# A change to a kernel

A Trainium2 kernel in raw Bass. Each change is traced through the code before it is run; then its result is given, and at the end why.

## The inputs

From the reference program:

~~~python
kernel_name = 'mk_decoder_postln_d1_seqx_r4_8337d4'
~~~

The reference program's inputs, by name, type and shape:

~~~text
x: float32 [16, 256, 256]
ctx_1024: float32 [16, 256, 256]
L0_attn_Wk: float32 [256, 256]
L0_attn_Wq: float32 [256, 256]
L0_attn_Wv: float32 [256, 256]
L0_attn_Wo: float32 [256, 256]
L0_attn_bo: float32 [256]
L0_attn_kln_g: float32 [16]
L0_attn_kln_b: float32 [16]
L0_attn_qln_g: float32 [16]
L0_attn_qln_b: float32 [16]
L0_xattn_Wq: float32 [256, 256]
L0_xattn_bq: float32 [256]
L0_xattn_Wk: float32 [256, 256]
L0_xattn_bk: float32 [256]
L0_xattn_Wv: float32 [256, 256]
L0_xattn_bv: float32 [256]
L0_xattn_Wo: float32 [256, 256]
L0_xattn_bo: float32 [256]
L0_ffn_router_w: float32 [8, 256]
L0_ffn_w1: float32 [8, 512, 256]
L0_ffn_b1: float32 [8, 512]
L0_ffn_w2: float32 [8, 256, 512]
L0_ffn_b2: float32 [8, 256]
~~~

## The kernel

This version passes the check below. Parts that the changes do not touch are left out, as marked.

~~~python
from contextlib import ExitStack
from itertools import count as counting
import numpy as np
import concourse.bass as bass
from concourse import mybir
F32 = mybir.dt.float32
BF16 = mybir.dt.bfloat16
I32 = mybir.dt.int32
ALU = mybir.AluOpType
ACT = mybir.ActivationFunctionType
AX = mybir.AxisListType
P = 128
B, T, E, H = 16, 256, 256, 16
D = E // H
NT = T // P
KC = E // P
N = B * T
NE, F, TOPK = 8, 512, 2
FC = F // P
EPS = 1e-5
GRP = 4
NG = H // GRP
PADDED = 32
STRIPS = P // PADDED
MASKED = -1e30
LOWEST = -3e38
MAGIC = 0x5F3759DF - 2 ** 31
REGION = N + P
PADS = NE * REGION
ROW = 272
COL_CW, COL_ID = E, E + NE
TILES = (TOPK * N - P) // P + NE
# ... lines 33 to 38 stand in the diff
SUM_AT, LAY_AT = 2, 3
SCORE_AT, MAXT_AT, EXP_AT, WEIGH_AT = 8, 12, 13, 14
OUT_AT, PROJECT_AT, MOMENTS_AT, ROOT_AT, LN_AT = 18, 19, 21, 23, 24
LOGITS_AT = 25
LATE = BLOCKS - 4
# ... lines 44 to 46 left out
ROUTED = NT * max(BATCHES.values())
# ... lines 48 to 56 left out
MEASURE_AT = {0: 45, 1: 49, 2: 53, 3: 57, 4: 61, 5: 65}
ROOTS_AT = {0: 49, 1: 53, 2: 57, 3: 61, 4: 65}
SCALE_ROWS_AT = {0: 54, 1: 58, 2: 62, 3: 66, 4: 69}
# ... lines 60 to 65 left out
def block_at(q, at):
    n, rest = divmod(q - at, 4)
    return n if rest == 0 and 0 <= n < BLOCKS else None
# ... lines 69 to 75 left out
def crossed(n):
    return n >= B
def ring_places():
    jobs = []
    def place(name, n, only=True):
        if n is not None and only:
            jobs.append((name, n))
    for q in range(QUARTERS):
        r = q % 4
        if r == 0:
            place("maxT", block_at(q, MAXT_AT))
        elif r == 2:
            place("o0", block_at(q, OUT_AT))
        elif r == 3:
            place("onT", block_at(q, PROJECT_AT))
        place("pv", group_at(q, WEIGH_AT))
        if r == 0:
            place("qk0", block_at(q, QK_AT))
            n = block_at(q, LN_AT)
            place("x2T", n, n is not None and crossed(n))
# ... lines 96 to 107 stand in the diff
            place("wo", block_at(q, PROJECT_AT))
            place("rank", routed_at(q, RANK_AT))
        if q == FRONT_TURNED:
            place("table", 0)
    place("table", 1)
    return {job: i for i, job in enumerate(jobs)}
RING = ring_places()
def decoder_block(nc, x, xT, ctxT, wqk_self, wv_self, wo_self, wq_x, wk_x, wv_x, wo_x, bo_self, bo_x,
                  gains, shifts, bq_x, bk_x, bv_x, rope, router, w1, b1, w2, b2, consts, tables, out):
    p_dram = nc.dram_tensor("p_dram", (TOPK * N + 2 * NE * P, E), F32, kind="Internal").ap()
    xs_dram = nc.dram_tensor("xs_dram", (PADS + NE * P, ROW), F32, kind="Internal").ap()
    with ExitStack() as ctx:
        def sb(name, shape, dt=F32):
            return ctx.enter_context(nc.sbuf_tensor(name, shape, dt))
        def sem(name):
            return ctx.enter_context(nc.semaphore(name))
        def sems(name, n):
            return [sem(f"{name}_{p}") for p in range(n)]
        def apart(eng):
            eng.sem_inc(passed, 1)
        ident = sb("ident", [P, P])
        identb = sb("identb", [P, P], BF16)
        strips = sb("strips", [P, STRIPS, P], BF16)
        trib = sb("trib", [P, P], BF16)
        onesb = sb("onesb", [P, P], BF16)
        small = sb("small", [P, 256])
        w_self = sb("w_self", [P, KC * 4 * E])
        w_qk = w_self[:, 0:KC * 2 * E].rearrange("p (c e) -> p c e", c=KC)
        w_v = w_self[:, KC * 2 * E:KC * 3 * E].rearrange("p (c e) -> p c e", c=KC)
        w_o = w_self[:, KC * 3 * E:KC * 4 * E].rearrange("p (c e) -> p c e", c=KC)
        wx_q = sb("wx_q", [P, KC, E])
        wx_k = sb("wx_k", [P, KC, E])
# ... lines 140 to 146 stand in the diff
        cs = sb("cs", [P, 2, NT, 2, D])
        rb = sb("rb", [P, NT, 2 * E])
        rw = sb("rw", [P, KC, NE])
        w2s = sb("w2s", [P, FC, NE, E])
        rows_all = sb("rows_all", [P, N // P, ROW])
# ... lines 152 to 155 left out
        pT = sb("pT", [P, 2, GRP, NT * T])
        vaug = sb("vaug", [P, 4, NT, H, PADDED])
        oT = sb("oT", [P, 2, NG, T])
        qkn = sb("qkn", [P, 2, NT, 2 * E])
        sq = sb("sq", [P, NT, 2 * E])
# ... lines 161 to 167 left out
        part = sb("part", [P, 2, 3, GRP, NG])
# ... lines 169 to 171 left out
        vv = sb("vv", [P, 4 + 64])
# ... lines 173 to 181 left out
        ohb = sb("ohb", [P, ROUTED + 1, NE], BF16)
# ... lines 183 to 190 left out
        zrow = sb("zrow", [P, ROW])
# ... lines 192 to 216 left out
        ye = sq[:].rearrange("p t e -> p (t e)")[:, 0:OUT_BUFFERS * E].rearrange("p (a e) -> p a e", a=OUT_BUFFERS)
# ... lines 218 to 221 left out
        hpre = qkn[:, 0]
        hact = qkn[:, 1]
        def halves(group):
# ... lines 225 to 227 left out
            elif group < 3:
                flat, first = vflat[:, 2 * NT * H * PADDED:], 2
            elif group < 7:
                flat, first = rows_all[:].rearrange("p t e -> p (t e)"), 3
# ... lines 232 to 235 left out
        cst = pflat[:, 0:3 * P].rearrange("p (a t) -> p a t", a=3)
        bqk = spare[:, 0:2 * E].rearrange("p (q e) -> p q e", q=2)
        turned_bias = spare[:, 512:512 + 2 * E].rearrange("p (q e) -> p q e", q=2)
        bv = spare[:, 1024:1024 + E]
        bvT = spare[:, 1280:1280 + E].rearrange("p (c t) -> p c t", c=KC)
        gb = pflat[:, 1536:1536 + 2 * NT * 2 * D].rearrange("p (a t q d) -> p a t q d", a=2, t=NT, q=2)
        gp = pflat[:, 1792:1792 + 4 * P].rearrange("p (j h d) -> p j h d", j=4, d=D)
        wm = pflat[:, 2816:2816 + 64]
        columns4 = pflat[:, 3072:3072 + 4 * P].rearrange("p (j t) -> p j t", j=STRIPS)
        PS = ctx.enter_context(nc.psum_tensor("PS", [P, 4096], F32))
        def bank(k):
            return PS[:, k * 512:(k + 1) * 512]
# ... lines 248 to 258 stand in the diff
        xin_in, xb_in = sems("xin_in", 2), sems("xb_in", 2)
        ring_filled = [sem("ring_filled_0"), sem("ring_filled_1")]
        ring_drained = [sem("ring_drained_0"), sem("ring_drained_1")]
        squared, head_var = sem("squared"), sem("head_var")
        chain_link, scaled = sem("chain_link"), sem("scaled")
        eps_ready, log_ready, seeded = sem("eps_ready"), sem("log_ready"), sem("seeded")
        rope_link, summed, roped = sem("rope_link"), sem("summed"), sem("roped")
        scores_pe, max_a, max_b = sem("scores_pe"), sem("max_a"), sem("max_b")
        combined, max_in = sem("combined"), sems("max_in", NG)
        scoresT_pe, exp_a, exp_b = sem("scoresT_pe"), sem("exp_a"), sem("exp_b")
        masked = sem("masked")
        rec_ready = sem("rec_ready")
        xb_ready, y_link = sem("xb_ready"), sem("y_link")
        shift_ready, row_ready = sem("shift_ready"), sem("row_ready")
        router_link, gap_ready, odds_ready = sem("router_link"), sem("gap_ready"), sem("odds_ready")
        hot_ready, cw_ready, rank_ready = sem("hot_ready"), sem("cw_ready"), sem("rank_ready")
        place_ready, place_link, prob_ready = sem("place_ready"), sem("place_link"), sem("prob_ready")
        scattered_front, scattered_rest = sem("scattered_front"), sem("scattered_rest")
        moe_in, biases_in = sem("moe_in"), sem("biases_in")
        table_link, table_ready = sem("table_link"), sem("table_ready")
        columns_ready, measured = sem("columns_ready"), sem("measured")
        pads_out = sem("pads_out")
        rows_in = sems("rows_in", ROW_BUFFERS)
        w1_in = sems("w1_in", W1_BUFFERS)
        xsT_pe, xsT_ready, h_pe, hpre_ready = sem("xsT_pe"), sem("xsT_ready"), sem("h_pe"), sem("hpre_ready")
        hact_ready, y_pe = sem("hact_ready"), sem("y_pe")
        biased, rowid_ready = sem("biased"), sem("rowid_ready")
        stored = sems("stored", OUT_BUFFERS)
# ... lines 287 to 293 stand in the diff
        pcol = small[:, 16:17]
        idcol = small[:, 17:18]
        jrow = small[:, 32:32 + N // P]
        tri8 = small[:, 128:192].rearrange("p (e f) -> p e f", e=NE)
# ... lines 298 to 302 left out
        def ring_slot(job):
            return bank(6 + RING[job] % 2)
# ... lines 305 to 313 left out
        def await_drained(eng, job):
            eng.wait_ge(drained_by(job), RING[job] // 2 + 1)
        def columns(normed, ended):
            lo = 2 if ended is not None else 4
            hi = 4 + 64 if normed is not None and not crossed(normed) else 4
            return (lo, hi) if hi > lo else None
        def tile_rows(n, t):
            return rows_all[:, (n % B) * NT + t, 0:E]
# ... lines 322 to 351 left out
        def _(sp):
            def load_xin(n):
                if n is None:
                    return
                if n >= 2:
                    await_filled(sp, ("v", n - 2))
                src = (ctxT if crossed(n) else xT).rearrange("(c p) n -> p c n", p=P)
                s = n % B
                sp.dma_start(xin[:, n % 2], src[:, :, s * T:(s + 1) * T]).then_inc(xin_in[n % 2], 16)
            def load_xb(n):
                if n is None or crossed(n):
                    return
                if n >= 2:
                    await_drained(sp, ("wo", n - 2))
                src = x.rearrange("(n p) e -> p n e", p=P)
                sp.dma_start(xb[:, n % 2], src[:, n * NT:(n + 1) * NT, :]).then_inc(xb_in[n % 2], 16)
            def lay_max(n):
                if n is None:
                    return
                await_drained(sp, ("maxT", n))
                for g in range(NG):
                    first = D if g < 2 else 0
                    sp.dma_start(qkT[first:P:PADDED, n % 3, 0, g], nmaxT[g:H:NG, :]).then_inc(max_in[g], 16)
            def lay_pads(n):
                first = 2 * (n - 2)
                if n == 2:
                    sp.wait_ge(zrow_ready, 1)
                for k in range(first, first + 2):
                    if not 0 <= k < PADS // (CHUNKS * P):
                        continue
                    dst = xs_dram[k * CHUNKS * P:(k + 1) * CHUNKS * P, :].rearrange("(a p) w -> p a w", p=P)
                    sp.dma_start(dst, zrow[:].unsqueeze(1).to_broadcast([P, CHUNKS, ROW])).then_inc(pads_out, 16)
                if n == 2:
                    dst = xs_dram[PADS:PADS + NE * P, :].rearrange("(a p) w -> p a w", p=P)
                    sp.dma_start(dst, zrow[:].unsqueeze(1).to_broadcast([P, NE, ROW])).then_inc(pads_out, 16)
            def load_first(j):
                if j >= TILES:
                    return
                e = expert_of(sp, j)
                if j == 2:
                    sp.wait_ge(scoresT_pe, NG * (BLOCKS - 2))
                if j >= W1_BUFFERS:
                    sp.wait_ge(h_pe, j - W1_BUFFERS + 1)
                sp.dma_start(w1_buffer(j), w1[:, :, bass.ds(e, 1), :].rearrange("p c o f -> p c (o f)")
                             ).then_inc(w1_in[j % W1_BUFFERS], 16)
            def load_rows(j):
                if j >= TILES:
                    return
                if j == FRONT:
                    sp.wait_ge(scattered_rest, 16 * TOPK * (N - FRONT_TOKENS) // P)
                await_table(sp, j)
                start = sp.value_load(table_of(j)[:, 1, j:j + 1], min_val=0, max_val=PADS + NE * P - P)
                if j >= ROW_BUFFERS:
# ... lines 405 to 414 stand in the diff
                             (wx_v[:], wv_x), (wx_o[:], wo_x), (bo[:, 1], bo_x), (bqk[:, 0], bq_x),
                             (bqk[:, 1], bk_x), (bv, bv_x), (cs[:], rope), (rw[:], router)):
                sp.dma_start(dst, src).then_inc(late_in, 16)
            for q in range(QUARTERS):
                lay_max(block_at(q, MAXT_AT))
                n = block_at(q, V_AT - 7)
                if n is not None and n >= 2:
                    load_xin(n)
# ... lines 423 to 426 left out
                if q == TILES_AT - 2:
                    await_filled(sp, ("pv", (BLOCKS - 3, NG - 1)))
                    sp.wait_ge(pads_out, PADS_DONE)
                    sp.wait_ge(scattered_front, 16 * TOPK * (FRONT_TOKENS // P))
# ... lines 431 to 434 left out
                if n == B + 3:
                    await_filled(sp, ("wo", B - 1))
                    sp.dma_start(b2s, b2).then_inc(biases_in, 16)
                if n == B - 2:
                    for c in range(FC):
                        src = b1[0:1, :, c * P:(c + 1) * P].rearrange("o e (p u) -> p e (o u)", u=1)
                        sp.dma_start(b1T[:, :, c:c + 1], src, allow_slow_non_contiguous=True
                                     ).then_inc(biases_in, 16)
            def fetch_group(group):
                if group == 0:
                    await_filled(sp, ("pv", (BLOCKS - 1, NG - 1)))
                for o in range(OUT_BUFFERS):
                    sp.wait_ge(stored[o], 16 * stored_by(DONE_BY[group], o))
                n, r0 = NORM_GROUPS[group], P * sum(NORM_GROUPS[:group])
                src = p_dram[0:TOPK * N, :].rearrange("(k n) e -> k n e", k=TOPK)[:, r0:r0 + n * P, :]
# ... lines 450 to 452 left out
            def send_group(group):
                n, r0 = NORM_GROUPS[group], P * sum(NORM_GROUPS[:group])
                sp.wait_ge(normed, group + 1)
# ... lines 456 to 472 left out
            sp.wait_ge(out_done, 16 * GROUPS)
        @block.tensor
        def _(pe):
            def score(u):
# ... lines 477 to 480 left out
                if g == 0:
                    await_drained(pe, ("qT", n))
                    await_drained(pe, ("kT", n))
# ... lines 484 to 491 left out
                if not cross:
                    if k == 0:
                        pe.wait_ge(mask_ready, 1)
# ... lines 495 to 539 left out
            def weigh(u):
# ... lines 541 to 545 left out
                if g == 0:
                    await_drained(pe, ("v", n))
# ... lines 548 to 589 left out
            def project_qk(n, t):
# ... lines 591 to 593 left out
                if t == 0:
# ... lines 595 to 597 left out
                    if crossed(n):
                        await_drained(pe, ("x1T", n))
# ... lines 600 to 611 left out
            def project_v(n):
# ... lines 613 to 615 left out
                if n == 0:
                    pe.wait_ge(mid_in, 16 * N_MID)
# ... lines 618 to 624 left out
            def turn_qk(name, n, qk):
                if n is None:
                    return
                job = (name, n)
                if crossed(n):
                    pe.wait_ge(roped, n - B + 1)
                else:
                    pe.wait_ge(scaled, n + 1)
                await_room(pe, job)
                for c in range(KC):
                    for t in range(NT):
                        e0 = qk * E + c * P
                        ins = pe.transpose(ring_slot(job)[:, c * T + t * P:c * T + (t + 1) * P],
                                           qkn[:, n % 2, t, e0:e0 + P], ident[:])
                ins.then_inc(filled_by(job), 1)
            def turn_o(n, t):
# ... lines 641 to 643 left out
                await_drained(pe, ("pv", (n, NG - 1)))
# ... lines 645 to 649 left out
            def turn_on(n):
# ... lines 651 to 653 left out
                await_drained(pe, ("o0", n))
                await_drained(pe, ("o1", n))
# ... lines 656 to 661 left out
            def project_o(n):
# ... lines 663 to 665 left out
                await_drained(pe, ("onT", n))
# ... lines 667 to 673 left out
            def rate(n):
                if n is None or not crossed(n):
                    return
                job = ("logits", n)
                await_drained(pe, ("x2T", n))
# ... lines 679 to 684 left out
            def count_tokens(n):
# ... lines 686 to 692 left out
                hot = ohb[:].rearrange("p j e -> p (j e)")
                pe.matmul(o[:, 0:(nt + 1) * NE], trib[:], hot[:, 0:(nt + 1) * NE], start=True, stop=False,
                          skip_group_check=True)
                for d in range(1, nt + 1):
                    ins = pe.matmul(o[:, d * NE:(nt + 1) * NE], onesb[:], hot[:, 0:(nt + 1 - d) * NE],
                                    start=False, stop=(d == nt), skip_group_check=True)
                ins.then_inc(filled_by(job), 1)
            def prepare_gains():
                pe.wait_ge(gp_ready, 1)
                for j in range(4):
                    ins = pe.transpose(bank(0)[:, j * P:(j + 1) * P], gp[:, j].rearrange("p h d -> p (h d)"),
                                       ident[:])
                ins.then_inc(gp_pe, 1)
# ... lines 706 to 717 stand in the diff
                job = ("table", which)
                pe.wait_ge(columns_ready, 3 * (which + 1))
                await_room(pe, job)
                for i in range(3):
                    ins = pe.transpose(ring_slot(job)[:, i * P:(i + 1) * P], wide[:, i, :], ident[:])
                ins.then_inc(filled_by(job), 1)
            def moe_bank(n, j):
                return bank(2 * n + j % 2)
            def turn_tile(j):
# ... lines 727 to 734 left out
                for c in range(KC):
                    ins = pe.transpose(moe_bank(0, j)[:, c * P:(c + 1) * P],
                                       rows[:, j % ROW_BUFFERS, c * P:(c + 1) * P], ident[:])
# ... lines 738 to 754 left out
            def second_layer(j):
# ... lines 756 to 761 left out
                if j >= 2:
                    pe.wait_ge(biased, j - 1)
                for c in range(FC):
                    w = w2s[:, c, bass.ds(e, 1), :].rearrange("p o f -> p (o f)")
# ... lines 766 to 776 stand in the diff
                if r == 0:
                    turn_max(block_at(q, MAXT_AT))
                elif r == 2:
                    turn_o(block_at(q, OUT_AT), 0)
                elif r == 3:
                    turn_on(block_at(q, PROJECT_AT))
                if q >= NG * BLOCKS + SCORE_AT:
# ... lines 784 to 788 left out
                first_layer(q - TILES_AT - 1)
                turn_tile(q - TILES_AT)
                if r == 0:
                    project_qk(block_at(q, QK_AT), 0)
# ... lines 793 to 813 stand in the diff
                second_layer(q - TILES_AT - 2)
            for j in range(EARLY, TILES + 2):
                first_layer(j - 1)
                turn_tile(j)
# ... lines 818 to 821 left out
        def _(act):
# ... lines 823 to 832 left out
            def drain_x1T(n):
                if n is None or not crossed(n):
# ... lines 835 to 837 left out
                if n > B:
                    await_filled(act, ("qk1", n - 1))
                act.activation(x1T[:].rearrange("p c t -> p (c t)"), ring_slot(job), ACT.Copy
                               ).then_inc(drained_by(job), 1)
            def drain_x2T(n):
                if n is None or not crossed(n):
# ... lines 844 to 859 left out
            def weights(u, half):
# ... lines 861 to 869 left out
                src = ST_HALF[half].rearrange("p (i c) -> p i c", i=2)[:, :, 0:wide]
# ... lines 871 to 882 left out
            def drain_qk(n, t):
# ... lines 884 to 887 left out
                if t == 0 and n >= 2:
                    await_filled(act, ("kT", n - 2))
                act.activation(qkn[:, n % 2, t, :], ring_slot(job), ACT.Copy).then_inc(drained_by(job), 1)
            def drain_v(n):
# ... lines 892 to 895 left out
                if n == 0:
                    act.wait_ge(pool_ready, N_POOL)
                if n >= 4:
                    await_filled(act, ("pv", (n - 4, NG - 1)))
                act.activation(vaug[:, n % 4, :, :, 0:D],
                               ring_slot(job).rearrange("p (t h d) -> p t h d", t=NT, d=D), ACT.Copy
                               ).then_inc(drained_by(job), 1)
            def drain_turned(name, n, qk):
                if n is None:
                    return
                job = (name, n)
                await_filled(act, job)
                if n >= 3:
                    act.wait_ge(scoresT_pe, NG * (n - 2))
                if n == 0:
                    act.wait_ge(gv_ready, 1)
                for b in range(2):
                    dst = qkT[:, n % 3, qk, 2 * b:2 * b + 2, :].rearrange("p g t -> p (g t)")
                    if crossed(n):
                        factor, term = within[:, b:b + 1], beyond[:, b:b + 1] if qk else none[:]
                    else:
# ... lines 917 to 924 stand in the diff
                if n >= 1:
                    act.wait_ge(head_var, n)
                act.activation(sq[:].rearrange("p t e -> p (t e)"), qkn[:, n % 2].rearrange("p t e -> p (t e)"),
                               ACT.Square, scale=float(D) ** -0.5).then_inc(squared, 1)
            n_seed = counting(1)
            def seed_roots(normed, ended):
# ... lines 931 to 936 left out
                if at[1] > 4:
                    act.wait_ge(head_var, normed + 1)
# ... lines 939 to 943 left out
                act.activation(chain[:, 0, c], vv[:, c], ACT.Ln, bias=eps[:, 0:1]).then_inc(log_ready, 1)
                act.wait_ge(log_ready, i)
                act.activation(chain[:, 1, c], chain[:, 0, c], ACT.Exp, scale=-0.5).then_inc(seeded, 1)
            def normalise(n):
# ... lines 948 to 950 left out
                for t in range(NT):
                    ins = act.activation(tile_rows(n, t), y[:, n % 2, t, :], ACT.Identity, bias=shift[:, t:t + 1],
                                         scale=chain[:, 1, 2 + t:3 + t])
# ... lines 954 to 960 left out
            def turn_out(j):
                if not 0 <= j < TILES:
                    return
                if j == 0:
                    await_filled(act, ("qk1", BLOCKS - 1))
# ... lines 966 to 968 left out
                act.activation(xsT[:, j % 2], bank(j % 2)[:, 0:E], ACT.Copy
# ... lines 970 to 977 left out
            for q in range(QUARTERS):
# ... lines 979 to 982 left out
                elif r == 2:
                    square(block_at(q, SQUARE_AT))
                elif r == 3:
                    seed_roots(block_at(q, CHAIN_AT), block_at(q, ROOT_AT))
                    drain_onT(block_at(q, PROJECT_AT))
                drain_pv(group_at(q, WEIGH_AT))
                weights(group_at(q, EXP_AT), 0)
                weights(group_at(q, EXP_AT), 1)
                if r == 0:
# ... lines 992 to 1007 stand in the diff
                                     scale=ls[:, group % 4, 1, i:i + 1])
                if i == NORM_GROUPS[group] - 1:
                    ins.then_inc(normed, 1)
            for j in range(EARLY - 1, TILES):
                turn_out(j + 1)
                gelu(j)
                place = group_step(j, SCALE_ROWS_AT, 2)
                if place is not None:
                    group, step = place
# ... lines 1017 to 1019 left out
            def seed_group(group):
# ... lines 1021 to 1023 left out
                act.activation(t0, moments[:, group % 4, 0:n, 1], ACT.Ln, bias=eps[:, 1:2]).then_inc(tail_log, 1)
                act.wait_ge(tail_log, i)
                act.activation(yy, t0, ACT.Exp, scale=-0.5).then_inc(tail_seeded, 1)
# ... lines 1027 to 1033 left out
            normalise_group(ENDING[0])
            seed_group(ENDING[2])
            normalise_group(ENDING[1])
            normalise_group(ENDING[2])
            seed_group(ENDING[3])
# ... lines 1039 to 1064 stand in the diff
            dve.tensor_reduce(within[:], ident[:].rearrange("p (i b d) -> p b i d", i=GRP, b=2), AX.XY, ALU.add)
            for b in range(2):
                dve.tensor_reduce(beyond[:, b:b + 1], ident[:, D * (1 - b):P:PADDED], AX.X, ALU.add)
            dve.wait_ge(mid_in, 16 * N_MID)
            for a in range(2):
# ... lines 1070 to 1075 stand in the diff
                dve.memset(begun[:, 0], 0.0)
                dve.tensor_scalar(tokid[:], jrow, float(P), pcol, ALU.mult, ALU.add
                                  ).then_inc(init_link, 1)
                dve.wait_ge(init_link, next(n_init))
                dve.tensor_scalar(zrow[:, COL_ID:COL_ID + NE], iota8, float(P), idcol, ALU.mult, ALU.add
                                  ).then_inc(init_link, 1)
# ... lines 1082 to 1103 stand in the diff
                    return
                n, g = u
                if half == 0:
                    dve.wait_ge(scores_pe, NG * n + g + 1)
                    if g == 0 and n >= 2:
                        await_filled(dve, ("maxT", n - 2))
                src = S_HALF[half].rearrange("p (i c) -> p i c", i=2)
                i0 = 2 * half
                if crossed(n):
                    dst = part[:, n % 2, 0:2, i0:i0 + 2, g].rearrange("p b i -> p i b")
                    src = src.rearrange("p i (b k) -> p i b k", b=2)
                else:
                    dst = part[:, n % 2, :, i0:i0 + 2, g].rearrange("p b i -> p i b")
                    src = src[:, :, 0:P + T].rearrange("p i (b k) -> p i b k", b=3)
                dve.tensor_reduce(dst, src, AX.X, ALU.max, negate=True).then_inc((max_a, max_b)[half], 1)
            def combine(n):
                if n is None or crossed(n):
# ... lines 1121 to 1126 left out
            def take_roots(normed, ended):
# ... lines 1128 to 1136 left out
                dve.scalar_tensor_tensor(out=t1, in0=vv[:, c], scalar=EPS, in1=t0, op0=ALU.add, op1=ALU.mult
# ... lines 1138 to 1142 left out
                if ended is not None:
                    if ended >= 1:
                        dve.wait_ge(row_ready, ended)
                    dve.scalar_tensor_tensor(out=shift[:], in0=vv[:, 0:2], scalar=-1.0, in1=chain[:, 1, 2:4],
                                             op0=ALU.mult, op1=ALU.mult).then_inc(shift_ready, 1)
            def scale_heads(n):
                if n is None or crossed(n):
                    return
                for t in range(NT):
# ... lines 1152 to 1159 stand in the diff
                                  ).then_inc(head_var, 1)
            def rotate(n, t):
                if n is None or not crossed(n):
                    return
                job = (("qk0", "qk1")[t], n)
                await_filled(dve, job)
                await_filled(dve, ("kT", n - 2))
                if n > B:
                    dve.wait_ge(summed, 2 * (n - 1 - B) + t + 1)
                else:
                    dve.wait_ge(head_var, B)
                src = ring_slot(job).rearrange("p (q h d) -> p q h d", q=2, d=D)
                a = qkn[:, n % 2, t].rearrange("p (q h d) -> p q h d", q=2, d=D)
                s = sq[:, t].rearrange("p (q h d) -> p q h d", q=2, d=D)
                h = D // 2
                def table(j, lo, hi):
                    return cs[:, j, t, :, lo:hi].unsqueeze(2).to_broadcast([P, 2, H, hi - lo])
                dve.tensor_tensor(a, src, table(0, 0, D), ALU.mult)
                dve.tensor_tensor(s[:, :, :, 0:h], src[:, :, :, h:D], table(1, 0, h), ALU.mult)
                dve.tensor_tensor(s[:, :, :, h:D], src[:, :, :, 0:h], table(1, h, D), ALU.mult
                                  ).then_inc(drained_by(job), 1)
            def sum_turn(n, t):
                if n is None or not crossed(n):
                    return
                await_drained(dve, (("qk0", "qk1")[t], n))
                dve.tensor_tensor(qkn[:, n % 2, t], qkn[:, n % 2, t], sq[:, t], ALU.add).then_inc(summed, 1)
            def lay_out(n):
                if n is None or not crossed(n):
# ... lines 1188 to 1194 left out
            def divide(n, t):
# ... lines 1196 to 1200 left out
                dve.reciprocal(rec[:, t, :], m[:, :, D]).then_inc(rec_ready, 1)
# ... lines 1202 to 1204 left out
                dve.tensor_tensor(on[:, t, :].rearrange("p (i b d) -> p b i d", b=2, d=D),
                                  m[:, :, 0:D].rearrange("p (b i) d -> p b i d", b=2),
                                  bc(rec[:, t, :].rearrange("p (b i) -> p b i", b=2), D), ALU.mult).then_inc(drained_by(job), 1)
# ... lines 1208 to 1217 left out
            def moments_of(n):
                if n is None:
                    return
                await_drained(dve, ("wo", n))
# ... lines 1222 to 1224 left out
                for t in range(NT):
                    dve.bn_aggr(vv[:, t:t + 3:2], bst[:, t, :]).then_inc(y_link, 1)
                    dve.wait_ge(y_link, next(n_y))
            def take_logits(n):
# ... lines 1229 to 1237 left out
                await_drained(dve, job)
            def best(src, k, nt):
                rev_t = rev[:].unsqueeze(1).to_broadcast([P, nt, NE])
                hit = sel[:, 0:nt, 0, :]
                dve.tensor_reduce(top[:, k, 0:nt], src, AX.X, ALU.max).then_inc(router_link, 1)
                dve.wait_ge(router_link, next(n_route))
                dve.tensor_tensor(hit, src, bc(top[:, k, 0:nt], NE), ALU.is_ge).then_inc(router_link, 1)
# ... lines 1245 to 1247 left out
                dve.tensor_reduce(first[:, k, 0:nt], hit, AX.X, ALU.max).then_inc(router_link, 1)
# ... lines 1249 to 1285 left out
            def take_ranks(n):
# ... lines 1287 to 1298 left out
                await_drained(dve, job)
# ... lines 1300 to 1345 left out
            def widen_columns(which):
                if which == 1:
                    await_drained(dve, ("table", 0))
# ... lines 1349 to 1358 left out
            def take_table(which):
# ... lines 1360 to 1366 left out
                await_drained(dve, job)
                dve.sem_inc(table_ready, 1)
            def add_first_bias(j):
# ... lines 1370 to 1372 left out
                if j == 0:
                    dve.wait_ge(biases_in, 16 * (FC + 1))
                    await_filled(dve, ("kT", BLOCKS - 1))
# ... lines 1376 to 1403 left out
            for q in range(QUARTERS):
# ... lines 1405 to 1407 left out
                if r == 0:
                    take_ranks(routed_at(q, PLACE_AT))
                    maxima(group_at(q, SCORE_AT), 0)
                    maxima(group_at(q, SCORE_AT), 1)
# ... lines 1412 to 1414 left out
                elif r == 1:
                    maxima(group_at(q, SCORE_AT), 0)
                    maxima(group_at(q, SCORE_AT), 1)
# ... lines 1418 to 1421 left out
                elif r == 2:
                    maxima(group_at(q, SCORE_AT), 0)
                    divide(block_at(q, OUT_AT), 0)
                    maxima(group_at(q, SCORE_AT), 1)
# ... lines 1426 to 1431 left out
                else:
                    maxima(group_at(q, SCORE_AT), 0)
                    maxima(group_at(q, SCORE_AT), 1)
                    combine(block_at(q, MAXT_AT - 1))
                    take_roots(block_at(q, CHAIN_AT), block_at(q, ROOT_AT))
                    lay_out(block_at(q, LAY_AT))
# ... lines 1438 to 1447 stand in the diff
                elif q == FRONT_COUNTED:
                    count_front()
                elif q == FRONT_ORDERED:
                    order_tiles(1)
# ... lines 1452 to 1496 left out
            def add_halves_at(j):
                place = group_step(j, MEASURE_AT)
                if place is not None:
                    add_halves(*place)
            def measure_at(j):
                place = group_step(j, MEASURE_AT)
                if place is not None:
                    measure_rows(*place)
                place = group_step(j, ROOTS_AT)
# ... lines 1506 to 1553 left out
        def _(pool):
            pool.memset(vaug[:], 1.0).then_inc(pool_ready, 1)
            def prepare_rope(step):
# ... lines 1557 to 1563 left out
                if step == 0:
                    pool.wait_ge(late_in, 16 * N_LATE)
# ... lines 1566 to 1579 left out
            def add_bias(n):
                if n is None:
                    return
                if crossed(n):
                    s = n - B
                    pool.wait_ge(row_ready, s + 1)
                    await_drained(pool, ("wo", n - 2))
                    src = rows_all[:, s * NT:(s + 1) * NT, 0:E]
                    if n == B:
                        pool.wait_ge(bo_ready, 1)
                else:
                    pool.wait_ge(xb_in[n % 2], 16 * (n // 2 + 1))
                    src = xb[:, n % 2]
# ... lines 1593 to 1640 left out
            def scatter(q):
                for last in BATCHES:
# ... lines 1643 to 1652 left out
                    u = group_at(q + 1, SCORE_AT)
                    if u is not None:
                        pool.wait_ge(scores_pe, NG * u[0] + u[1] + 1)
                    for c in range(2 * j, ends):
                        apart(pool)
                        pool.indirect_dma_start(
                            out=xs_dram,
                            out_offset=bass.IndirectOffsetOnAxis(ap=posi[:, batch_index(last), c:c + 1], axis=0),
                            in_=rows_all[:, t0 + c // TOPK, :], in_offset=None
# ... lines 1662 to 1671 left out
            for q in range(QUARTERS):
# ... lines 1673 to 1675 left out
                mask(group_at(q, EXP_AT), 0)
                mask(group_at(q, EXP_AT), 1)
                combine_weights(routed_at(q, RANK_AT))
                find_places(routed_at(q, PLACE_AT))
# ... lines 1680 to 1686 stand in the diff
                store_tile(j)
def shape_constants():
    ident = np.eye(P, dtype=np.float32)
    later = np.triu(np.ones((P, P), np.float32), 1)
    cst = np.stack([ident, later * np.float32(MASKED), later], axis=1)
    small = np.zeros((P, 256), np.float32)
    small[:, 0:8] = np.arange(NE)
    small[:, 8:16] = np.arange(NE) * REGION
    small[:, 16] = np.arange(P)
    small[:, 17] = np.arange(P) + N
    small[:, 32:32 + TILES] = np.arange(TILES)
    small[:, 128:192] = np.tril(np.ones((NE, NE), np.float32)).reshape(-1)
    inv = (1.0 / np.float32(10000.0) ** (np.arange(0, D, 2, dtype=np.float32) / np.float32(D))).astype(np.float32)
    ang = np.arange(T, dtype=np.float32)[:, None] * inv
    ang = np.concatenate([ang, ang], 1)
    sign = np.concatenate([-np.ones(D // 2), np.ones(D // 2)]).astype(np.float32)
    rope = np.stack([np.cos(ang), np.sin(ang) * sign]).astype(np.float32)
    rope = rope.reshape(2, NT, P, 1, D).transpose(2, 0, 1, 3, 4)
    rope = np.concatenate([rope * np.float32(D ** -0.5), rope], axis=3)
    return cst, small, np.ascontiguousarray(rope)
def kernel(**inputs):
# ... lines 1708 to 1714 left out
    def qk(q, k):
        return np.broadcast_to(np.stack([q, k]), (P, NT, 2, D))
    cst, small, rope = shape_constants()
# ... lines 1718 to 1752 left out
~~~

## The check

Each version is built for the chip and then run in the instruction-level simulator with its race detector on. The run must end, and the outputs must be finite and agree with the reference within bounds. A version can fail by a data race, a semaphore race, a deadlock, NaN or inf, wrong values, a read of memory that it has not written, or a refusal by the build. The simulator fills memory that was never written with NaN and refuses most reads of bytes that still belong to an earlier tile.

## Change 1, to the kernel above

~~~diff
--- before.py
+++ after.py
@@ -33,6 +33,7 @@
 ROW_BUFFERS, OUT_BUFFERS, W1_BUFFERS = 7, 3, 4
 ROWS_AHEAD, W1_AHEAD = 4, 2
 CHUNKS = 11
+WARM = 32
 BLOCKS = 2 * B
 QK_AT, V_AT, SQUARE_AT, VAR_AT, CHAIN_AT, SCALE_AT = 0, 2, 2, 2, 3, 4
 TURN_X1, TURN_Q, TURN_K = -1, 5, 6
@@ -96,12 +97,14 @@
         elif r == 1:
             n = block_at(q, LOGITS_AT)
             place("logits", n, n is not None and crossed(n))
+            place("qT", block_at(q, TURN_Q), q < SCORE_AT)
             place("qk1", block_at(q, QK_AT + 1))
-            place("qT", block_at(q, TURN_Q))
+            place("qT", block_at(q, TURN_Q), q >= SCORE_AT)
         elif r == 2:
             place("o1", block_at(q, OUT_AT))
+            place("kT", block_at(q, TURN_K), q < SCORE_AT)
             place("v", block_at(q, V_AT))
-            place("kT", block_at(q, TURN_K))
+            place("kT", block_at(q, TURN_K), q >= SCORE_AT)
         else:
             n = block_at(q, TURN_X1)
             place("x1T", n, n is not None and crossed(n))
@@ -140,7 +143,6 @@
         wx_v = sb("wx_v", [P, KC, E])
         wx_o = sb("wx_o", [P, KC, E])
         bo = sb("bo", [P, 2, E])
-        gv = sb("gv", [P, 4])
         gvb = sb("gvb", [P, 2, 2, 2])
         within, beyond, none = sb("within", [P, 2]), sb("beyond", [P, 2]), sb("none", [P, 1])
         eps = sb("eps", [P, 2])
@@ -248,11 +250,12 @@
         S_BANK, ST_BANK = (2, 3, 0, 1), (2, 3, 4, 5)
         S_HALF, ST_HALF = (PS[:, 1024:2048], PS[:, 0:1024]), (PS[:, 1024:2048], PS[:, 2048:3072])
         passed = sem("passed")
-        early_in, mid_in, late_in = sem("early_in"), sem("mid_in"), sem("late_in")
+        weights_in, early_in, mid_in, late_in = sem("weights_in"), sem("early_in"), sem("mid_in"), sem("late_in")
+        warm_ready, square_link = sem("warm_ready"), sem("square_link")
         ident_ready, centered = sem("ident_ready"), sem("centered")
         mask_laid, mask_pe, mask_ready = sem("mask_laid"), sem("mask_pe"), sem("mask_ready")
         init_link, pool_ready, zrow_ready = sem("init_link"), sem("pool_ready"), sem("zrow_ready")
-        gp_ready, gp_pe, gv_taken, gv_ready = sem("gp_ready"), sem("gp_pe"), sem("gv_taken"), sem("gv_ready")
+        gp_ready, gp_pe, gv_ready = sem("gp_ready"), sem("gp_pe"), sem("gv_ready")
         rope_ready = sem("rope_ready")
         bvT_pe, bvT_ready = sem("bvT_pe"), sem("bvT_ready")
         vbias_pe, bo_ready, bias_link = sem("vbias_pe"), sem("bo_ready"), sem("bias_link")
@@ -287,7 +290,7 @@
         halves_in, added = sems("halves_in", GROUPS), sem("added")
         moments_ready, tail_log, tail_seeded = sem("moments_ready"), sem("tail_log"), sem("tail_seeded")
         norm_link, norm_ready, normed, out_done = sem("norm_link"), sem("norm_ready"), sem("normed"), sem("out_done")
-        N_EARLY, N_MID, N_LATE, N_POOL = 2, 4, 12, 1
+        N_EARLY, N_MID, N_LATE, N_POOL = 1, 4, 12, 1
         PADS_DONE = 16 * (PADS // (CHUNKS * P) + 1)
         iota8 = small[:, 0:8]
         iota8_region = small[:, 8:16]
@@ -405,10 +408,10 @@
                     sp.wait_ge(rowid_ready, j - ROW_BUFFERS + 1)
                 sp.dma_start(rows[:, j % ROW_BUFFERS, :], xs_dram[bass.ds(start, P), :]
                              ).then_inc(rows_in[j % ROW_BUFFERS], 16)
+            sp.dma_start(w_qk, wqk_self).then_inc(weights_in, 16)
+            load_xin(0)
             sp.dma_start(cst, consts).then_inc(early_in, 16)
-            sp.dma_start(w_qk, wqk_self).then_inc(early_in, 16)
-            load_xin(0)
-            for dst, src in ((small[:], tables), (w_v, wv_self), (gb[:, 0], gains), (gb[:, 1], shifts)):
+            for dst, src in ((gb[:, 0], gains), (gb[:, 1], shifts), (small[:], tables), (w_v, wv_self)):
                 sp.dma_start(dst, src).then_inc(mid_in, 16)
             load_xin(1)
             for dst, src in ((w_o, wo_self), (bo[:, 0], bo_self), (wx_q[:], wq_x), (wx_k[:], wk_x),
@@ -706,12 +709,12 @@
             def turn_bias():
                 pe.wait_ge(late_in, 16 * N_LATE)
                 for c in range(KC):
-                    ins = pe.transpose(bank(1)[:, c * P:(c + 1) * P], bv[:, c * P:(c + 1) * P], ident[:])
+                    ins = pe.transpose(bank(4)[:, c * P:(c + 1) * P], bv[:, c * P:(c + 1) * P], ident[:])
                 ins.then_inc(bvT_pe, 1)
             def fold_bias():
                 pe.wait_ge(bvT_ready, 1)
                 for c in range(KC):
-                    ins = pe.matmul(bank(4)[:, 0:E], bvT[:, c, :], wx_o[:, c, :], start=(c == 0),
+                    ins = pe.matmul(bank(5)[:, 0:E], bvT[:, c, :], wx_o[:, c, :], start=(c == 0),
                                     stop=(c == KC - 1))
                 ins.then_inc(vbias_pe, 1)
             def turn_table(which):
@@ -766,11 +769,15 @@
                     ins = pe.matmul(moe_bank(2, j)[:, 0:E], hact[:, j % 2, c * P:(c + 1) * P], w,
                                     start=(c == 0), stop=(c == FC - 1))
                 ins.then_inc(y_pe, 1)
-            pe.wait_ge(ident_ready, 1)
-            pe.wait_ge(mask_laid, 1)
-            for j in range(STRIPS):
-                ins = pe.transpose(bank(5)[:, j * P:(j + 1) * P], columns4[:, j, :], ident[:])
-            ins.then_inc(mask_pe, 1)
+            def lay_strips():
+                pe.wait_ge(ident_ready, 1)
+                pe.wait_ge(mask_laid, 1)
+                for j in range(STRIPS):
+                    ins = pe.transpose(bank(5)[:, j * P:(j + 1) * P], columns4[:, j, :], ident[:])
+                ins.then_inc(mask_pe, 1)
+            pe.wait_ge(warm_ready, 1)
+            for j in range(WARM):
+                pe.matmul(bank(4)[:, 0:P], onesb[:], onesb[:], start=True, stop=True)
             for q in range(QUARTERS):
                 r = q % 4
                 score(group_at(q, SCORE_AT))
@@ -793,21 +800,28 @@
                     turn_x2(block_at(q, LN_AT))
                 elif r == 1:
                     rate(block_at(q, LOGITS_AT))
+                    if q < SCORE_AT:
+                        turn_qk("qT", block_at(q, TURN_Q), 0)
                     project_qk(block_at(q, QK_AT + 1), 1)
-                    turn_qk("qT", block_at(q, TURN_Q), 0)
+                    if q >= SCORE_AT:
+                        turn_qk("qT", block_at(q, TURN_Q), 0)
                 elif r == 2:
                     turn_o(block_at(q, OUT_AT), 1)
+                    if q < SCORE_AT:
+                        turn_qk("kT", block_at(q, TURN_K), 1)
                     project_v(block_at(q, V_AT))
-                    turn_qk("kT", block_at(q, TURN_K), 1)
+                    if q >= SCORE_AT:
+                        turn_qk("kT", block_at(q, TURN_K), 1)
                 else:
                     turn_x1(block_at(q, TURN_X1))
                     project_o(block_at(q, PROJECT_AT))
                     count_tokens(routed_at(q, RANK_AT))
-                if q == 0:
+                if q == 1:
+                    lay_strips()
                     prepare_gains()
-                elif q == 6:
+                elif q == 9:
                     turn_bias()
-                elif q == 7:
+                elif q == 11:
                     fold_bias()
                 elif q == FRONT_TURNED:
                     turn_table(0)
@@ -917,8 +931,21 @@
                         factor, term = gvb[:, 0, b, qk:qk + 1], gvb[:, 1, b, qk:qk + 1]
                     ins = act.activation(dst, ring_slot(job), ACT.Identity, bias=term, scale=factor)
                 ins.then_inc(drained_by(job), 1)
+            def square_first(t):
+                await_drained(act, (("qk0", "qk1")[t], 0))
+                act.activation(sq[:, t], qkn[:, 0, t], ACT.Square, scale=float(D) ** -0.5).then_inc(squared, 1)
+            def prepare():
+                pe_gains = bank(0).rearrange("p (j t) -> p j t", j=4)[:, :, 0]
+                act.wait_ge(gp_pe, 1)
+                for b in range(2):
+                    keep = within[:, b:b + 1]
+                    act.activation(gvb[:, 0, b], pe_gains[:, 0:2], ACT.Identity, bias=none[:], scale=keep)
+                    act.activation(gvb[:, 1, b, 0:1], pe_gains[:, 2:3], ACT.Identity, bias=none[:], scale=keep)
+                    ins = act.activation(gvb[:, 1, b, 1:2], pe_gains[:, 3:4], ACT.Identity,
+                                         bias=beyond[:, b:b + 1], scale=keep)
+                ins.then_inc(gv_ready, 1)
             def square(n):
-                if n is None or crossed(n):
+                if n is None or crossed(n) or n < 2:
                     return
                 await_drained(act, ("qk0", n))
                 await_drained(act, ("qk1", n))
@@ -992,16 +1019,26 @@
                     drain_qk(block_at(q, QK_AT), 0)
                     drain_x2T(block_at(q, LN_AT))
                 elif r == 1:
+                    if q < SCORE_AT:
+                        drain_turned("qT", block_at(q, TURN_Q), 0)
                     drain_qk(block_at(q, QK_AT + 1), 1)
-                    drain_turned("qT", block_at(q, TURN_Q), 0)
+                    if q >= SCORE_AT:
+                        drain_turned("qT", block_at(q, TURN_Q), 0)
                 elif r == 2:
+                    if q < SCORE_AT:
+                        drain_turned("kT", block_at(q, TURN_K), 1)
                     drain_v(block_at(q, V_AT))
-                    drain_turned("kT", block_at(q, TURN_K), 1)
+                    if q >= SCORE_AT:
+                        drain_turned("kT", block_at(q, TURN_K), 1)
                 else:
                     drain_x1T(block_at(q, TURN_X1))
                     exp_gap(routed_at(q, RANK_AT))
                 turn_out(q - TILES_AT)
                 gelu(q - TILES_AT - 1)
+                if q < 2:
+                    square_first(q)
+                elif q == 3:
+                    prepare()
             def normalise_rows(group, i):
                 d = halves(group)
                 ins = act.activation(d[:, 1, i], d[:, 0, i], ACT.Identity, bias=ls[:, group % 4, 4, i:i + 1],
@@ -1039,26 +1076,20 @@
             normalise_group(ENDING[3])
         @block.vector
         def _(dve):
-            dve.wait_ge(early_in, 16 * N_EARLY)
-            dve.tensor_copy(ident[:], cst[:, 0, :]).then_inc(ident_ready, 1)
+            dve.memset(onesb[:], 1.0).then_inc(warm_ready, 1)
             n_init = counting(1)
-            for i in range(GRP):
-                ins = dve.tensor_copy(columns4[:, :, PADDED * i:PADDED * (i + 1)],
-                                      cst[:, 1, :].rearrange("p (j m) -> p j m", j=STRIPS))
-            ins.then_inc(mask_laid, 1)
+            dve.wait_ge(weights_in, 16)
             heads = w_qk.rearrange("p c (h d) -> p (c h) d", d=D)
             dve.tensor_reduce(wm, heads, AX.X, ALU.add).then_inc(init_link, 1)
             dve.wait_ge(init_link, next(n_init))
             dve.scalar_tensor_tensor(out=heads, in0=bc(wm, D), scalar=-1.0 / D, in1=heads, op0=ALU.mult,
                                      op1=ALU.add).then_inc(centered, 1)
-            dve.tensor_copy(identb[:], cst[:, 0, :])
-            dve.tensor_copy(trib[:], cst[:, 2, :])
-            dve.memset(onesb[:], 1.0)
-            dve.wait_ge(mask_pe, 1)
-            dve.tensor_copy(strips[:].rearrange("p j q -> p (j q)"), bank(5)).then_inc(mask_ready, 1)
-            dve.memset(ohb[:], 0.0)
-            dve.memset(rows_all[:, :, COL_CW:], 0.0)
-            dve.memset(zrow[:], 0.0)
+            dve.wait_ge(early_in, 16 * N_EARLY)
+            dve.tensor_copy(ident[:], cst[:, 0, :]).then_inc(ident_ready, 1)
+            for i in range(GRP):
+                ins = dve.tensor_copy(columns4[:, :, PADDED * i:PADDED * (i + 1)],
+                                      cst[:, 1, :].rearrange("p (j m) -> p j m", j=STRIPS))
+            ins.then_inc(mask_laid, 1)
             dve.memset(none[:], 0.0)
             dve.memset(eps[:, 0:1], EPS).then_inc(eps_ready, 1)
             dve.memset(eps[:, 1:2], 4 * EPS).then_inc(eps_ready, 1)
@@ -1070,6 +1101,15 @@
                 src = gb[:, a, 0].unsqueeze(2).to_broadcast([P, 2, P // D, D])
                 ins = dve.tensor_scalar(gp[:, 2 * a:2 * a + 2], src, float(E) ** -0.25, None, ALU.mult)
             ins.then_inc(gp_ready, 1)
+            def take_strips():
+                dve.tensor_copy(identb[:], cst[:, 0, :])
+                dve.wait_ge(mask_pe, 1)
+                dve.tensor_copy(strips[:].rearrange("p j q -> p (j q)"), bank(5)).then_inc(mask_ready, 1)
+            def prepare_routing():
+                dve.tensor_copy(trib[:], cst[:, 2, :])
+                dve.memset(ohb[:], 0.0)
+                dve.memset(rows_all[:, :, COL_CW:], 0.0)
+                dve.memset(zrow[:], 0.0)
             def prepare_tables():
                 dve.tensor_scalar(rev[:], iota8, -1.0, float(NE), ALU.mult, ALU.add)
                 dve.tensor_copy(carries[:, 0], iota8_region)
@@ -1082,22 +1122,12 @@
                 dve.wait_ge(init_link, next(n_init))
                 dve.tensor_scalar(zrow[:, COL_ID:COL_ID + NE], zrow[:, COL_ID:COL_ID + NE], float(N), None, ALU.add
                                   ).then_inc(zrow_ready, 1)
-            def prepare():
-                dve.wait_ge(gp_pe, 1)
-                dve.tensor_copy(gv[:], bank(0).rearrange("p (j t) -> p j t", j=4)[:, :, 0]).then_inc(gv_taken, 1)
-                dve.wait_ge(gv_taken, 1)
-                for b in range(2):
-                    dve.tensor_scalar(gvb[:, 0, b], gv[:, 0:2], within[:, b:b + 1], None, ALU.mult)
-                    dve.tensor_scalar(gvb[:, 1, b, 0:1], gv[:, 2:3], within[:, b:b + 1], None, ALU.mult)
-                    ins = dve.tensor_scalar(gvb[:, 1, b, 1:2], gv[:, 3:4], within[:, b:b + 1], beyond[:, b:b + 1],
-                                            ALU.mult, ALU.add)
-                ins.then_inc(gv_ready, 1)
             def take_bias():
                 dve.wait_ge(bvT_pe, 1)
-                dve.tensor_copy(bvT.rearrange("p c t -> p (c t)"), bank(1)[:, 0:E]).then_inc(bvT_ready, 1)
+                dve.tensor_copy(bvT.rearrange("p c t -> p (c t)"), bank(4)[:, 0:E]).then_inc(bvT_ready, 1)
             def add_folded():
                 dve.wait_ge(vbias_pe, 1)
-                dve.tensor_tensor(bo[:, 1], bank(4)[:, 0:E], bo[:, 1], ALU.add).then_inc(bo_ready, 1)
+                dve.tensor_tensor(bo[:, 1], bank(5)[:, 0:E], bo[:, 1], ALU.add).then_inc(bo_ready, 1)
             n_chain, n_rope, n_y, n_rec, n_route = (counting(1) for _ in range(5))
             def maxima(u, half):
                 if u is None:
@@ -1152,8 +1182,21 @@
                     heads = qkn[:, n % 2, t].rearrange("p (h d) -> p h d", d=D)
                     ins = dve.tensor_tensor(heads, heads, bc(chain[:, 1, 4 + 32 * t:36 + 32 * t], D), ALU.mult)
                 ins.then_inc(scaled, 1)
+            def square_second(t):
+                await_drained(dve, (("qk0", "qk1")[t], 1))
+                dve.scalar_tensor_tensor(out=sq[:, t], in0=qkn[:, 1, t], scalar=1.0 / D, in1=qkn[:, 1, t],
+                                         op0=ALU.mult, op1=ALU.mult).then_inc(square_link, 1)
+            def early_variances(n, t):
+                if n == 0:
+                    dve.wait_ge(squared, t + 1)
+                else:
+                    dve.wait_ge(square_link, t + 1)
+                ins = dve.tensor_reduce(vv[:, 4 + 32 * t:36 + 32 * t], sq[:, t].rearrange("p (h d) -> p h d", d=D),
+                                        AX.X, ALU.add)
+                if t == 1:
+                    ins.then_inc(head_var, 1)
             def variances(n):
-                if n is None or crossed(n):
+                if n is None or crossed(n) or n < 2:
                     return
                 dve.wait_ge(squared, n + 1)
                 dve.tensor_reduce(vv[:, 4:], sq[:].rearrange("p t (h d) -> p (t h) d", d=D), AX.X, ALU.add
@@ -1438,10 +1481,21 @@
                     residual(block_at(q, PROJECT_AT))
                     weigh_choices(routed_at(q, RANK_AT))
                 if q == 0:
-                    prepare()
-                elif q == 6:
+                    early_variances(0, 0)
+                elif q == 1:
+                    take_strips()
+                elif q == 2:
+                    early_variances(0, 1)
+                elif q == 4:
+                    prepare_routing()
+                    square_second(0)
+                    early_variances(1, 0)
+                elif q == 5:
+                    square_second(1)
+                    early_variances(1, 1)
+                elif q == 10:
                     take_bias()
-                elif q == 8:
+                elif q == 12:
                     add_folded()
                 elif q == 9:
                     prepare_tables()
@@ -1680,7 +1734,7 @@
                 scatter(q)
                 if 0 <= q - 16 < 4 * NT:
                     prepare_rope(q - 16)
-                if q == 12:
+                if q == 14:
                     pool.dma_start(w2s[:], w2).then_inc(moe_in, 16)
                 store_tile(q - TILES_AT - 3)
             for j in range(EARLY - 3, TILES):
~~~

### Trace

1. Hunks in order.
 - `WARM = 32` is a constant.
 - `ring_places`: for `q < SCORE_AT` (8), `qT` comes before `qk1` and `kT` before `v`.
 - Buffer `gv` goes.
 - Semaphores: `weights_in`, `warm_ready`, `square_link` added; `gv_taken` removed. `N_EARLY` goes 2 to 1.
 - SP: `w_qk` load first on `weights_in`, then `xin`, then `cst`; mid loads reordered.
 - PE: bias transpose to bank 4, fold to bank 5; mask strips become `lay_strips` at q=1; 32 warm matmuls into bank 4; gains at q=1; bias at q=9 and 11.
 - ACT: `square_first`, `prepare` (writes `gvb`), `square` only for n>=2.
 - DVE preamble reordered: `onesb` first, head centering next, `ident` and `columns4` after it. `take_strips`, `prepare_routing`, `square_second`, `early_variances` added; `prepare` removed; bias steps at q=10 and 12.
 - Pool: `w2s` load at q=14.

2. Ring. At q=5 the placement is qT(0), qk1(1). PE runs `turn_qk("qT"...)` and then `project_qk(...,1)`; ACT drains in the same order. At q=6 kT(0) precedes v(1) in all three places. At q=9, qk1 then qT in all three. The indices and queues agree.

3. Semaphore `squared`. `square_first` increments at q=0 and q=1, giving 2. Block 2 makes it 3, and `variances(2)` waits `n + 1` = 3. For the last self block n=15 the value is 16. `early_variances(0,t)` waits 1, 2. Closed. For blocks 0 and 1 `head_var` rises only at `if t == 1`: 1 after block 0, 2 after block 1; `square(2)` waits 2. Closed by `if t == 1:`.

4. Does the shared `sq` break? ACT writes `sq[:, 0]` at q=0, and DVE reads it behind `squared >= 1`. `square_second(0)` rewrites it at q=4. In between, DVE's `take_roots(0)` at q=3 consumes roots that ACT seeds only after `act.wait_ge(head_var, normed + 1)`; the wait for those seeds is among the omitted lines. `square_second` to `early_variances(1,t)` is linked by `square_link` 1 and 2. ACT's rewrite for block 2 waits `head_var` 2. Scales: ACT squares x/4, DVE computes x·x/16; equal.

5. Does q=4/5 deadlock? DVE at q=4 waits for qk0(1) drained, which ACT does at q=4 from PE's q=4 matmul. PE's qT(0) at q=5 needs `scaled >= 1`; SCALE_AT=4 puts `scale_heads(0)` in q=4, whose call is not printed; the end-of-body q==4 branch waits only on qk0(1), which needs no qT. ACT's qT drain waits `gv_ready`, which ACT itself raised at q=3. No cycle. At q=1, PE waits `mask_laid` and `gp_ready`, both in DVE's preamble, and DVE waits `mask_pe` afterwards.

6. ACT `prepare`. It reads bank 0, `within`, `beyond`, `none` after `act.wait_ge(gp_pe, 1)`. PE's gains transposes wait `gp_ready`, which DVE raises after writing those three. Reading PSUM on ACT is legal. Bank 0's first score write at q=8 waits for `kT` drained, an ACT increment after `prepare`. Closed.

7. Banks 4 and 5. Warm matmuls read `onesb` after `warm_ready`; nothing reads their result. Bank 5 holds strips until DVE's copy raises `mask_ready`, which self scores wait for at q=8, before `fold_bias` at q=11. Bank 4 bvT: PE q=9, DVE q=10, PE waits `bvT_ready`. `add_folded` reads bank 5 at q=12, while transposed scores reach bank 5 around q=13. Those share banks 2 and 3 with the score halves DVE consumes at q=13, so a wait there would cover it; the deciding lines are left out.

8. `prepare_routing` at q=4 reads `cst[:, 2, :]` in `pflat` before `pT` is written at EXP_AT=13; DVE's later maxima lie between. `zrow` memset at q=4 precedes `prepare_tables` at q=9, where the `init_link` wait stands before the `zrow` write. Closed. `w2s` at q=14 is a later load behind the same `moe_in`.

9. DVE preamble. Old order: `tensor_copy(ident...)`, then `tensor_reduce(wm...).then_inc(init_link)`, then `dve.wait_ge(init_link, next(n_init))`, and a `mask_pe` wait (PE's transposes themselves wait `ident_ready`). Both waits prove the `ident` write complete before DVE reads it in `dve.tensor_reduce(within[:], ident[:]...)`.
 New order: the `init_link` wait comes before the `ident` copy, and the `mask_pe` wait has moved to q=1. After the copy come four `columns4` copies, `none` and two `eps` memsets, then the `within` reduction and two `beyond` reductions reading `ident`. The next wait, `mid_in`, follows those reductions.

10. Is that read ordered otherwise? DVE never waits on `ident_ready`, `mask_laid` or `eps_ready` there, and `early_in` is waited before the copy. The Trainium skill's Vector engine page says the DRAIN does not make a same-engine read-after-write safe, and that a semaphore is what orders it; it also says one intervening op removed the stale read on silicon, so the seven ops here make real staleness unlikely. The check uses a race detector, however.

11. How strictly does this kernel treat its own engine? `rotate` waits `head_var` and `summed`, both raised by DVE, before DVE overwrites `sq` that an earlier DVE instruction read, with many ops between. `prepare_tables` raises `init_link` on `tokid` and waits it before touching `zrow`, although `tokid` is not an input. The code orders distant same-engine conflicts with explicit waits. The `ident` to `within`/`beyond` pair is now the one dependency without any.

12. Weighing. Ring order, counts, banks and deadlock close, apart from the unseen bank 5 lines. The unlinked `ident` write and read on DVE is present on every schedule, is met in the preamble, and would be reported as a race on SBUF. The remaining doubt is whether the detector accepts a same-engine read with several ops between. The forecast is a data race.

Verdict before the run: it fails with a data race (chance of passing: 33 in 100).

### Result

The version failed with a data race.

~~~text
RaceCondition: Single-core race (core 0)
READ(ident) without proper synchronization with prior op WRITE(ident) which is DVE instruction #4, but this READ is only synchronized with DVE instructions through #2.
Prior Instruction I-16449 : DVE TensorCopy wait:S[early_in]>=16 out=[dt.float32@ident_set:[[128, 128], [1, 128]]] in=[dt.float32@pT_set:[[4096, 128], [1, 128]]]  update:S[ident_ready]++1
Current Instruction I-16457 : DVE TensorReduce out=[dt.float32@within_set:[[2, 128], [1, 2]]] in=[dt.float32@ident_set:[[128, 128], [16, 2], [32, 4], [1, 16]]] op=AluOpType.add axis=AxisListType.XY 
~~~

## Trying a fix

Step 9 found it: the message's DVE instruction #4 is the `ident` copy, and #2 is the `wm` reduction whose `init_link` is the last DVE increment waited for. The `within` and `beyond` reductions need a wait on `ident_ready`, which the copy itself raises.

~~~diff
--- before.py
+++ after.py
@@ -1094,4 +1094,5 @@
             dve.memset(eps[:, 0:1], EPS).then_inc(eps_ready, 1)
             dve.memset(eps[:, 1:2], 4 * EPS).then_inc(eps_ready, 1)
+            dve.wait_ge(ident_ready, 1)
             dve.tensor_reduce(within[:], ident[:].rearrange("p (i b d) -> p b i d", i=GRP, b=2), AX.XY, ALU.add)
             for b in range(2):
~~~

The copy raises `ident_ready` once, earlier in the same queue, so the wait orders all three reductions behind it and cannot deadlock. No count changes. The reuse of `sq` and `vv` seems covered by `head_var` and the seeded roots. What remains is a fault this first report hid, most likely at bank 5, where transposed scores follow `add_folded` and the guarding lines are not printed. Chance of passing: 82 in 100.

The patched version passed the check.

The run confirms that the wait on `ident_ready` closes the reported race and that this check meets no second fault; the patched version was not run on a chip. It cures the fault, since DVE waits on the copy's own increment. The reductions can no longer overlap that copy's completion; every part of the change stays. The forecast's worry about bank 5 guessed at left-out lines, and the check reported nothing there.

## Why change 1 failed

The rule, from the checker's report and the Vector engine page of the Trainium skill, is that program order on DVE does not by itself order a read after a write. In the passing kernel the copy stood ahead of both the `init_link` wait and the `mask_pe` wait, so either one covered the reads.

On a chip the harm is unclear (not run). The page measured stale reads between consecutive ops and says one intervening op removes them; seven stand here. It also says AWS's compiler treats such a pair as needing a semaphore.

The trace in hindsight. The forecast was right. Step 9 decided it, by listing both lost waits; step 10 counted the seven ops between correctly and separated chip from checker. Step 5 is wrong in one detail: the `q == 4` branch does not wait only on qk0(1), since `early_variances(1, 0)` also waits `square_link`, which DVE itself raises just before, so the conclusion of no cycle stands. Step 7's bank 5 doubt and step 4's wait for the seeds rested on left-out lines. The patched version keeps those parts and passes, which settles them for this check only. Step 11's claim of the "one dependency without any" was not derived from every line; the pass with one added wait supports it. Step 12's remaining doubt is settled for this pair: the detector reports the read although several ops stand between.

To carry over. When DVE setup code is reordered, list which earlier writes each moved wait used to cover, and check that every later DVE read of them still follows a wait on the increment of that write or of a later DVE compute instruction, directly or through another engine that waited for it (as the `mask_pe` wait did in the passing kernel), or an explicit drain.
